# A change to a kernel

A Trainium2 kernel in raw Bass. Each change is traced through the code before it is run; then its result is given, and at the end why.

## The inputs

From the reference program:

~~~python
kernel_name = 'mk_hybrid_d1_jaxref_r8_40dc5c'
~~~

The reference program's inputs, by name, type and shape:

~~~text
L0_attn_a_x: float32 [2, 1024, 128]
L0_attn_a_W: float32 [384, 128]
L0_attn_a_b: float32 [384]
L0_attn_b_norm_w: float32 [128]
L0_attn_b_w_q: float32 [128, 1024]
L0_attn_b_w_k: float32 [128, 1024]
L0_attn_b_w_v: float32 [128, 1024]
L0_attn_b_w_out: float32 [1024, 128]
L0_attn_b_scorer_w: float32 [128, 1]
L0_attn_b_scorer_b: float32 [1]
L0_ffn_weight_q: int8 [128, 128]
L0_ffn_weight_scale: float32 [128]
L0_ffn_bias: float32 [128]
~~~

## The kernel

This version passes the check below. Parts that the changes do not touch are left out, as marked.

~~~python
from contextlib import ExitStack
import concourse.bass as bass
from concourse import mybir
F32 = mybir.dt.float32
BF16 = mybir.dt.bfloat16
I32 = mybir.dt.int32
U32 = mybir.dt.uint32
ALU = mybir.AluOpType
ACT = mybir.ActivationFunctionType
X = mybir.AxisListType.X
P = 128
BATCH, SEQ, DIM = 2, 1024, 128
TILES = SEQ // P
NT = BATCH * TILES
BANK = 512
HEADS_A, HD_A = 16, 8
QUAD = 4
# ... lines 18 to 23 left out
HEADS_B, HD_B = 16, 64
PAIRS = HEADS_B // 2
PICKED = 32
KEYS = P + PICKED
MAX_UNITS = []
# ... lines 29 to 33 left out
for _c in range(SEQ // BANK):
    for _j in range(4 * (_c + 1)):
        _lo = max(BANK * _c, P * _j)
        _w = BANK * (_c + 1) - _lo
        PROB_GROUPS.append((_c, _j, _lo, _w, max(1, min(QUAD, BANK // _w))))
PROB_UNITS = []
for _g, (_c, _j, _lo, _w, _n) in enumerate(PROB_GROUPS):
    PROB_UNITS += [(_g, h, _n) for h in range(0, QUAD, _n)]
NG, NU = len(PROB_GROUPS), len(PROB_UNITS)
DIAG = [_j * P >= BANK * _c for _c, _j, *_ in PROB_GROUPS]
UNITS_OF = [[u for u, x in enumerate(PROB_UNITS) if x[0] == g] for g in range(NG)]
MASKED = [u for u, x in enumerate(PROB_UNITS) if DIAG[x[0]]]
def order_of_step():
    cols = [(PROB_GROUPS[g][3]) * n for g, _, n in PROB_UNITS]
    total, at, items, done = sum(cols), 0, [], []
    for u, c in enumerate(cols):
# ... lines 50 to 52 left out
    for g in range(NG):
        items.append((done[UNITS_OF[g][-1]] + SCORE_LAG + WEIGH_LAG, 1, "weigh", g))
# ... lines 55 to 63 left out
STEP = order_of_step()
PROB_SLOTS = NU // 2
SCORE_BANKS = 3
def last_in_bank(u):
    bank = u % SCORE_BANKS
    if u >= SCORE_BANKS:
        return u - SCORE_BANKS
    return max(v for v in range(2 * NU) if v % SCORE_BANKS == bank) - 2 * NU
# ... lines 72 to 85 left out
def build(nc, x, w, b, norm_w, w_q, w_k, w_v, w_out, scorer_w, scorer_b, ffn_w, ffn_s, ffn_b, out):
# ... lines 87 to 91 left out
    with ExitStack() as whole:
        def keep(name, shape, dt):
            return whole.enter_context(nc.sbuf_tensor(name, shape, dt))
        PS = whole.enter_context(nc.psum_tensor("PS", [P, 8, BANK], F32))
# ... lines 96 to 105 left out
def project_a(nc, PS, xs, ident, identb, causal, xv, w, b, q_dram, k_dram, v_dram):
    with ExitStack() as ctx:
# ... lines 108 to 178 left out
        def _(dve):
# ... lines 180 to 184 left out
            for i in range(BATCH):
                for k in range(2):
                    dve.wait_ge(q_ready, 2 * i + k + 1)
                    dve.tensor_scalar(qk[:, 0, i, BANK * k:BANK * (k + 1)], PS[:, 5, :], bcol[:, 0:1],
# ... lines 189 to 204 left out
        def _(act):
# ... lines 206 to 213 left out
            for i in range(BATCH):
                for k in range(2):
                    act.wait_ge(hT_ready, 2 * i + k + 1)
                    act.activation(hT[:, i, BANK * k:BANK * (k + 1)], PS[:, 1 + 2 * i + k, :], ACT.Copy).then_inc(hT_copied, 1)
            for i in range(BATCH):
                for k in range(2):
                    act.wait_ge(k_ready, 2 * i + k + 1)
                    act.activation(qk[:, 1, i, BANK * k:BANK * (k + 1)], PS[:, 6, :], ACT.Identity,
# ... lines 222 to 229 left out
        def _(pe):
# ... lines 231 to 242 left out
            for i in range(BATCH):
                for k in range(2):
# ... lines 245 to 247 left out
                    pe.matmul(PS[:, 5, :], wT[:, 0], hT[:, i, BANK * k:BANK * (k + 1)], start=True, stop=True).then_inc(q_ready, 1)
                    pe.wait_ge(k_taken, n)
                    pe.matmul(PS[:, 6, :], wT[:, 1], hT[:, i, BANK * k:BANK * (k + 1)], start=True, stop=True).then_inc(k_ready, 1)
                    pe.wait_ge(v_taken, 4 * n)
                    for t in range(4):
                        mm = pe.matmul(PS[:, 7, P * t:P * (t + 1)], hT[:, i, BANK * k + P * t:BANK * k + P * (t + 1)], wT[:, 2],
# ... lines 254 to 270 left out
def attend_a(nc, PS, ident, identb, causal, q_dram, k_dram, v_dram, o_dram):
    with ExitStack() as ctx:
# ... lines 273 to 276 left out
        q1 = sb("q1", [P, 2, QUAD, SEQ], BF16)
        k1 = sb("k1", [P, 2, QUAD, SEQ], BF16)
# ... lines 279 to 281 left out
        probs = sb("probs", [P, PROB_SLOTS, BANK], F32)
        ob = sb("ob", [P, 2, BANK], F32)
# ... lines 284 to 293 left out
        scored, exped, masked, summed = sem("scored"), sem("exped"), sem("masked"), sem("summed")
# ... lines 295 to 313 left out
        def _(sp):
            for n in range(2):
                sp.sem_inc(o_out[n], 16 * START)
                sp.sem_inc(rows_loaded[n], 16 * START)
            sp.wait_ge(ones_made, 2)
            load_stacks(sp, 0, 0, q1, k1, max_loaded[0])
# ... lines 320 to 322 left out
            load_stacks(sp, 0, 1, q1, k1, max_loaded[1])
# ... lines 324 to 329 left out
            def step(i, par, more_max, more_prob):
                q = i * 2 + par
                if more_max:
                    sp.wait_ge(max_scored, q * MAX_SLOTS + MAX_SLOTS)
                    sp.sem_inc(sp_met, 1)
                    load_stacks(sp, i + 1, par, q1, k1, max_loaded[par])
                if more_prob:
                    sp.wait_ge(summed, q * NG + START)
                    sp.sem_inc(sp_met, 1)
                    load_stacks(sp, i + par, 1 - par, q2, k2, prob_loaded[1 - par])
                    load_v(sp, i + par, 1 - par)
                for c in range(2):
                    if c == 1 and more_prob:
                        load_rows(i + par, 1 - par)
                    sp.wait_ge(o_copied, q * 2 + c + 1 + START)
                    sp.sem_inc(sp_met, 1)
                    sp.dma_start(o_dram[par, bass.ds(i, 1), :, BANK * c:BANK * (c + 1)].rearrange("g p n -> p (g n)"),
                                 ob[:, c]).then_inc(o_out[c], 16)
            with sp.Fori(0, GROUPS - 1) as i:
                step(i, 0, True, True)
                step(i, 1, True, True)
            step(GROUPS - 1, 0, False, True)
            step(GROUPS - 1, 1, False, False)
# ... lines 353 to 355 left out
        def _(pool):
            for n, (buf, value) in enumerate(((q1, 0.0), (k1, 0.0), (q2, 0.0), (k2, 1.0))):
# ... lines 358 to 360 left out
            def step(i, par):
                for n, u in enumerate(MASKED):
                    g, h0, nh = PROB_UNITS[u]
                    w = PROB_GROUPS[g][3]
                    s = (NU * par + u) % PROB_SLOTS
                    pool.wait_ge(exped, i * (2 * NU) + NU * par + u + 1 + CREDIT)
                    pool.sem_inc(pool_met, 1)
                    v = probs[:, s, 0:nh * w].rearrange("p (h w) -> p h w", h=nh)[:, :, 0:P]
                    pool.affine_select(out=v, in_=v, compare_op=ALU.is_ge, fill=zero, base=0,
                                       pattern=[[0, nh], [1, P]], channel_multiplier=-1).then_inc(masked, 1)
            with pool.Fori(0, GROUPS - 1) as i:
                step(i, 0)
                step(i, 1)
            step(GROUPS - 1, 0)
            step(GROUPS - 1, 1)
        @block.vector
        def _(dve):
            dve.sem_inc(max_drained, MCREDIT)
            def maxima(i, par):
                q = i * 2 + par
                for k, (t, h0, nh) in enumerate(MAX_UNITS):
                    s = (MAX_SLOTS * par + k) % 2
                    w = P * (t + 1)
                    if w <= BANK:
                        per = min(nh, BANK // w) if t < 2 else 1
                        src = PS[:, 2 * s:2 * s + nh // per, 0:per * w]
                        src = src.rearrange("p b (h w) -> p (b h) w", w=w) if nh // per == 1 or per * w == BANK else src
# ... lines 388 to 390 left out
                    dve.tensor_reduce(neg[:, par, h0:h0 + nh, t], src, X, ALU.max, negate=True).then_inc(max_drained, 1)
# ... lines 392 to 405 left out
                dve.sem_inc(max_drained, 1)
# ... lines 407 to 412 left out
        def _(act):
            act.sem_inc(exped, CREDIT)
            act.sem_inc(o_copied, START)
            def step(i, par):
                q = i * 2 + par
                for u, (g, h0, nh) in enumerate(PROB_UNITS):
                    w = PROB_GROUPS[g][3]
                    at = NU * par + u
                    if at >= PROB_SLOTS:
                        act.wait_ge(summed, i * (2 * NG) + NG * ((at - PROB_SLOTS) // NU) + PROB_UNITS[(at - PROB_SLOTS) % NU][0] + 1 + START)
                    else:
                        act.wait_ge(summed, i * (2 * NG) + START)
                    act.wait_ge(scored, i * (2 * NU) + at + 1)
                    act.activation(probs[:, at % PROB_SLOTS, 0:nh * w], PS[:, 4 + at % SCORE_BANKS, 0:nh * w],
                                   ACT.Exp).then_inc(exped, 1)
                    if u == UNITS_OF[4][3]:
                        copy_out(i, par, 0)
                copy_out(i, par, 1)
# ... lines 431 to 435 left out
            with act.Fori(0, GROUPS - 1) as i:
                step(i, 0)
                step(i, 1)
            step(GROUPS - 1, 0)
            step(GROUPS - 1, 1)
        @block.tensor
        def _(pe):
            pe.sem_inc(summed, START)
            def maximum(i, par, k):
# ... lines 445 to 454 left out
                t, h0, nh = MAX_UNITS[k]
                w = P * (t + 1)
                for n in range(nh):
                    h = h0 + n
                    if w <= BANK:
                        per = BANK // w if t < 2 else 1
                        pieces = [(2 * s + n // per, (n % per) * w, 0, w)]
                    else:
                        pieces = [(2 * s, 0, 0, BANK), (2 * s + 1, 0, BANK, w - BANK)]
                    for bank, at, s0, ws in pieces:
                        last = s0 + ws == w
                        mm = pe.matmul(PS[:, bank, at:at + ws], q1[:, par, h, P * t:P * (t + 1)],
                                       k1[:, par, h, s0:s0 + ws], start=True, stop=not last)
                        if last:
                            mm = pe.matmul(PS[:, bank, at + ws - P:at + ws], identb[:], causal[:], start=False, stop=True)
                mm.then_inc(max_scored, 1)
            def score(i, par, u):
                g, h0, nh = PROB_UNITS[u]
# ... lines 473 to 477 left out
                pe.wait_ge(exped, i * (2 * NU) + last_in_bank(at) + 1 + CREDIT)
                for n in range(nh):
                    mm = pe.matmul(PS[:, 4 + at % SCORE_BANKS, n * w:(n + 1) * w], k2[:, par, h0 + n, P * j:P * (j + 1)],
                                   q2[:, par, h0 + n, lo:lo + w], start=True, stop=True)
                mm.then_inc(scored, 1)
            def weigh(i, par, g):
                q = i * 2 + par
                c, j, lo, w, per = PROB_GROUPS[g]
                last = UNITS_OF[g][-1]
                if DIAG[g]:
                    pe.wait_ge(masked, q * len(MASKED) + MASKED.index(last) + 1)
                else:
                    pe.wait_ge(exped, q * NU + last + 1 + CREDIT)
                if j == 0:
                    pe.wait_ge(o_copied, q * 2 + c + START)
                for h in range(QUAD):
                    u = UNITS_OF[g][h // per]
                    s = (NU * par + u) % PROB_SLOTS
                    mm = pe.matmul(PS[32 * h:32 * (h + 1), 7, lo - BANK * c:BANK], vb[:, par, j, h],
                                   probs[:, s, (h % per) * w:(h % per + 1) * w], start=j == 0, stop=j == 4 * c + 3)
                mm.then_inc(summed, 1)
            def step(i, par, ahead):
                i1, par1 = (i, 1) if par == 0 else (i + 1, 0)
                for what, n in STEP:
                    if what == "score":
                        score(i, par, n)
                    elif what == "weigh":
                        weigh(i, par, n)
                    elif ahead:
                        maximum(i1, par1, n)
            for k in range(MAX_SLOTS):
                maximum(0, 0, k)
            with pe.Fori(0, GROUPS - 1) as i:
                step(i, 0, True)
                step(i, 1, True)
            step(GROUPS - 1, 0, True)
            step(GROUPS - 1, 1, False)
def gather_a(nc, PS, xs, ident, o_dram):
    with ExitStack() as ctx:
# ... lines 517 to 542 left out
        def _(dve):
            for n in range(NT):
                bank = PS[:, n % 8, :].rearrange("p (h d) -> p h d", d=32)
                dve.wait_ge(turned, n + 1)
                dve.reciprocal(inv[:, n], bank[:, :, HD_A]).then_inc(inverted, 1)
                dve.wait_ge(inverted, n + 1)
                dve.tensor_tensor(y[:, n // TILES, n % TILES].rearrange("p (h d) -> p h d", d=HD_A), bank[:, :, 0:HD_A],
# ... lines 550 to 556 left out
def ffn(nc, PS, xs, identb, wq, ws, wb, out):
    with ExitStack() as ctx:
        def sb(name, shape, dt):
            return ctx.enter_context(nc.sbuf_tensor(name + ("_2" if out is not None else "_1"), shape, dt))
        def sem(name):
            return ctx.enter_context(nc.semaphore(name + ("_2" if out is not None else "_1")))
# ... lines 563 to 583 left out
        def _(sp):
            sp.dma_start(w64[:].rearrange("p c w -> p (c w)"), wq.bitcast(I32)).then_inc(w_in, 16)
            sp.dma_start(wsrow[:], over(ws[None], [P, P])).then_inc(w_in, 16)
            sp.dma_start(brow[:], over(wb[None], [P, P])).then_inc(w_in, 16)
            if out is not None:
# ... lines 589 to 654 left out
def attend_b(nc, PS, xs, ident, identb, causal, norm_w, w_q, w_k, w_v, w_out, scorer_w, scorer_b):
    with ExitStack() as ctx:
        def sb(name, shape, dt):
            return ctx.enter_context(nc.sbuf_tensor(name, shape, dt))
        wq = sb("wq", [P, HEADS_B * HD_B], F32)
        wk = sb("wk", [P, HEADS_B * HD_B], F32)
        wv = sb("wv", [P, HEADS_B * HD_B], F32)
# ... lines 662 to 666 left out
        pick_b(nc, PS, xs, ident, causal, norm_w, w_q, w_k, w_v, w_out, scorer_w, scorer_b, wq, wk, wv, wo, hT, masks, kT, vg)
        windows_b(nc, PS, xs, ident, identb, wq, wk, wv, wo, hT, masks, kT, vg)
def pick_b(nc, PS, xs, ident, causal, norm_w, w_q, w_k, w_v, w_out, scorer_w, scorer_b, wq, wk, wv, wo, hT, masks, kT, vg):
    with ExitStack() as ctx:
# ... lines 671 to 681 left out
        scores = sb("scores", [BATCH, SEQ], F32)
        left = sb("left", [BATCH, 2, SEQ], F32)
        top = sb("top", [BATCH, PICKED], F32)
        index = sb("index", [BATCH, PICKED], U32)
# ... lines 686 to 704 left out
        def _(sp):
# ... lines 706 to 710 left out
            for dst, src in ((wk, w_k), (wv, w_v), (wq, w_q)):
# ... lines 712 to 729 left out
        def _(dve):
# ... lines 731 to 742 left out
            chain(dve.tensor_scalar(scores[:], PS[0:BATCH, 4:6, :].rearrange("p b n -> p (b n)"), scb[:, 0:1], None, ALU.add))
            src = scores[:]
            for r in range(PICKED // 8):
                chain(dve.max(top[:, 8 * r:8 * r + 8], src))
                chain(dve.max_index(index[:, 8 * r:8 * r + 8], top[:, 8 * r:8 * r + 8], src))
# ... lines 748 to 750 left out
            dve.tensor_copy(indexf[:], index[:]).then_inc(indexed, 1)
# ... lines 752 to 771 left out
                        "p (g r d) -> p g r d", g=HEADS_B // 4, r=4)[:, :, r]
                    dve.tensor_copy(vg[32 * r:32 * (r + 1), i, :, r, 0:HD_B], src).then_inc(vg_copied, 1)
        @block.scalar
        def _(act):
            for i in range(BATCH):
                layer_norm_act(act, xc[:, i], sq[:, i], st[:, 2, i], i, centred, squared, varied, rooted)
                act.wait_ge(normed, i + 1)
                act.activation(sq[:, i], xn[:, i], ACT.Square).then_inc(squared2, 1)
                act.wait_ge(varied2, i + 1)
                act.activation(st2[:, 2, i], st2[:, 2, i], ACT.Sqrt).then_inc(rooted2, 1)
            act.wait_ge(s_in, 64)
            for i in range(BATCH):
                for k in range(2):
                    act.wait_ge(turned, 2 * i + k + 1)
                    act.activation(hT[:, i, BANK * k:BANK * (k + 1)], PS[:, 2 * i + k, :], ACT.Copy, scale=nw[:, 0:1]).then_inc(copied, 1)
            for i in range(BATCH):
                act.wait_ge(gathered, i + 1)
                act.activation(hg[:, i], over(PS[:, 7, PICKED * i:PICKED * (i + 1)][:, None], [P, 4, PICKED]), ACT.Copy,
                               scale=nw[:, 0:1]).then_inc(hg_copied, 1)
        @block.tensor
        def _(pe):
            for i in range(BATCH):
                pe.wait_ge(rmsed, i + 1)
                for t in range(TILES):
                    mm = pe.transpose(PS[:, 2 * i + t // 4, P * (t % 4):P * (t % 4 + 1)], hn[:, i, t], ident[:])
                    if t % 4 == 3:
                        mm.then_inc(turned, 1)
            pe.wait_ge(copied, 4)
            for k in range(2):
                for i in range(BATCH):
                    mm = pe.matmul(PS[0:BATCH, 4 + k, :], scw[:, i], hT[:, i, BANK * k:BANK * (k + 1)], start=i == 0, stop=i == BATCH - 1)
            mm.then_inc(scored, 1)
            pe.wait_ge(indexed, 1)
            pe.wait_ge(consts, 3)
            for i in range(BATCH):
                mm = pe.matmul(PS[:, 6, PICKED * i:PICKED * (i + 1)], rows[:, i], indexf[:], start=True, stop=True)
            mm.then_inc(spread, 1)
            for i in range(BATCH):
                pe.wait_ge(onehots, i + 1)
                if i:
                    pe.wait_ge(hg_copied, i)
                for t in range(TILES):
                    mm = pe.matmul(PS[:, 7, PICKED * i:PICKED * (i + 1)], hn[:, i, t], onehot[:, i, t], start=t == 0, stop=t == TILES - 1)
                mm.then_inc(gathered, 1)
            pe.wait_ge(hg_copied, BATCH)
            pe.wait_ge(w_in, 64)
            for r in range(PAIRS):
                mm = pe.matmul(PS[:, 0, BATCH * PICKED * r:BATCH * PICKED * (r + 1)], wk[:, P * r:P * (r + 1)], hg[:, :, 0], start=True, stop=True)
            mm.then_inc(kg_ready, 1)
            for i in range(BATCH):
                if i == 1:
                    pe.wait_ge(spread_copied, 1)
                for k in range(2):
                    mm = pe.matmul(PS[:, 2 + 2 * i + k, :], hg[:, i].rearrange("p r g -> p (r g)"), wv[:, BANK * k:BANK * (k + 1)],
                                   start=True, stop=True)
                mm.then_inc(vg_ready, 1)
def windows_b(nc, PS, xs, ident, identb, wq, wk, wv, wo, hT, masks, kT, vg):
    with ExitStack() as ctx:
        def sb(name, shape, dt):
            return ctx.enter_context(nc.sbuf_tensor(name, shape, dt))
        def sem(name):
            return ctx.enter_context(nc.semaphore(name))
        hw = sb("hw", [P, 2, P], F32)
        mw = sb("mw", [P, 2, KEYS], BF16)
        qT = sb("qT", [P, 2, PAIRS, P], F32)
        vw = sb("vw", [P, 2, HEADS_B, HD_B + 1], F32)
        nmax = sb("nmax", [P, 2, HEADS_B], F32)
        pr = sb("pr", [P, 2, HEADS_B, KEYS], F32)
        prg = sb("prg", [P, 2, HEADS_B, PICKED], F32)
        pT = sb("pT", [P, HEADS_B, P], F32)
        pgT = sb("pgT", [P, 4, P], F32)
        inv = sb("binv", [P, 2, HEADS_B], F32)
        o = sb("o", [P, HEADS_B, HD_B], F32)
        oT = sb("boT", [P, PAIRS, P], F32)
        h_in = [sem(f"h_in{i}") for i in range(2)]
        m_in = [sem(f"m_in{i}") for i in range(2)]
        v_ones = sem("v_ones")
        t_ready, t_taken = sem("t_ready"), sem("t_taken")
        s_ready, s_maxed, s_taken, exped = sem("s_ready"), sem("s_maxed"), sem("s_taken"), sem("bexped")
        o_ready, o_inv, o_taken = sem("o_ready"), sem("o_inv"), sem("o_taken")
# ... lines 852 to 869 stand in the diff
                sp.dma_start(hw[:, par], hT[:, par, bass.ds(i * P, P)]).then_inc(h_in[par], 16)
                sp.dma_start(mw[:, par], masks[:, par, bass.ds(i, 1)].rearrange("p o k -> p (o k)")).then_inc(m_in[par], 16)
            load(0, 0)
# ... lines 873 to 879 stand in the diff
                    load(i + 1, par)
            with sp.Fori(0, TILES - 1) as i:
                step(i)
        @block.gpsimd
        def _(pool):
            pool.memset(vw[:, :, :, HD_B:HD_B + 1], 1.0).then_inc(v_ones, 1)
# ... lines 886 to 892 stand in the diff
                per = nh // 2
                full = PS[:, s:s + 2, 0:KEYS * per].rearrange("p b (h k) -> p b h k", h=per)
# ... lines 895 to 902 stand in the diff
                                            ALU.subtract)
                ins.then_inc(s_taken, 1)
            def values(i, par, g):
                n = i * 2 + par
                bank = PS[:, 6 + (NO * par + g) % 2, 0:4 * (HD_B + 1)].rearrange("p (h d) -> p h d", h=4)
# ... lines 908 to 914 stand in the diff
            def output(i, par):
                n = i * 2 + par
# ... lines 917 to 951 stand in the diff
                elif name[0] == "v":
                    ins = act.activation(vw[:, par, 8 * k:8 * k + 8, 0:HD_B], bank.rearrange("p (h d) -> p h d", d=HD_B), ACT.Copy)
                elif name == "pg":
                    act.wait_ge(o_ready, n * NO + OC)
                    ins = act.activation(pgT[:], four, ACT.Copy)
                elif name[0] == "p":
                    ins = act.activation(pT[:, 4 * k:4 * k + 4], four, ACT.Copy)
# ... lines 959 to 1022 stand in the diff
                    for b in range(2):
                        lo = HD_B * b
                        pe.matmul(PS[:, s + b, KEYS * k:KEYS * (k + 1)], qT[lo:lo + HD_B, par, h0 // 2 + k],
                                  kT[lo:lo + HD_B, par, h0 // 2 + k], start=k == 0, stop=False, skip_group_check=True)
                for b in range(2):
                    mm = pe.matmul(PS[:, s + b, 0:KEYS * per], identb[:], over(mw[:, par][:, None], [P, per, KEYS]),
                                   start=False, stop=True, skip_group_check=True)
                mm.then_inc(s_ready, 1)
            def turn_probs(i, par, name):
                bank = item(i, par, name)
                if name == "pg":
                    pe.wait_ge(exped, (i * 2 + par) * 4 + 4)
                for r in range(4):
                    if name == "pg":
                        src = prg[:, par, 4 * r:4 * r + 4].rearrange("p h g -> p (h g)")
                    else:
                        src = pr[:, par, 4 * int(name[1]) + r, 0:P]
                    mm = pe.transpose(bank[:, P * r:P * (r + 1)], src, ident[:])
                mm.then_inc(t_ready, 1)
            def weigh(i, par, g):
                n = i * 2 + par
                bank = PS[:, 6 + (NO * par + g) % 2, 0:4 * (HD_B + 1)]
                pe.wait_ge(o_taken, n * NO + g - 1 + OC)
                pe.wait_ge(t_taken, t_index(i, par, f"p{g}") + 1)
                pe.matmul(bank, pgT[:, g], vg[:, par, g].rearrange("p h d -> p (h d)"), start=True, stop=False, skip_group_check=True)
                for r in range(4):
                    h = 4 * g + r
                    mm = pe.matmul(bank[:, (HD_B + 1) * r:(HD_B + 1) * (r + 1)], pT[:, h], vw[:, par, h], start=False, stop=r == 3,
                                   skip_group_check=True)
                mm.then_inc(o_ready, 1)
            def turn_values(i, par, k):
                n = i * 2 + par
                bank = item(i, par, f"o{k}")
                pe.wait_ge(o_taken, n * NO + 2 * k + 2 + OC)
                for r in range(4):
                    e = 2 * (4 * k + r)
                    mm = pe.transpose(bank[:, P * r:P * (r + 1)], o[:, e:e + 2].rearrange("p h d -> p (h d)"), ident[:])
                mm.then_inc(t_ready, 1)
            def output(i, par):
                n = i * 2 + par
                pe.wait_ge(t_taken, t_index(i, par, "o1") + 1)
                bank = PS[:, 6 + (NO * par + 4) % 2, 0:DIM]
                pe.wait_ge(o_taken, n * NO + 4 - 1 + OC)
# ... lines 1066 to 1101 stand in the diff
def kernel(**inputs):
    import numpy as _np
    import concourse.bacc as _bacc
    from concourse import mybir as _mybir
    from concourse.bass_utils import run_bass_kernel_spmd as _run
    nc = _bacc.Bacc("TRN2", target_bir_lowering=False, num_devices=1)
    arrays, args = {}, []
    for name in _INS:
        a = _np.ascontiguousarray(inputs[name])
        if a.dtype.kind in "iu":
            a = a.astype(_np.int64)
        arrays[f"in_{name}_dram"] = a
        args.append(nc.dram_tensor(f"in_{name}_dram", a.shape, _mybir.dt.from_np(a.dtype), kind="ExternalInput").ap())
    args.append(nc.dram_tensor("out_dram", (BATCH, SEQ, DIM), F32, kind="ExternalOutput").ap())
    build(nc, *args)
    return _run(nc, [arrays], core_ids=[0]).results[0]["out_dram"]
~~~

## The check

Each version is built for the chip and then run in the instruction-level simulator with its race detector on. The run must end, and the outputs must be finite and agree with the reference within bounds. A version can fail by a data race, a semaphore race, a deadlock, NaN or inf, wrong values, a read of memory that it has not written, or a refusal by the build. The simulator fills memory that was never written with NaN and refuses most reads of bytes that still belong to an earlier tile.

## Change 1, to the kernel above

~~~diff
--- before.py
+++ after.py
@@ -852,18 +852,22 @@
         sp_met = sem("bsp_met")
         block = ctx.enter_context(nc.Block())
         UNITS = [(0, 6), (6, 6), (12, 4)]
-        T = {"q0": 0, "q1": 1, "k0": 2, "k1": 3, "v0": 4, "v1": 5, "pg": 6, "p0": 7, "p1": 8, "p2": 9, "p3": 10, "o0": 11, "o1": 12}
-        NTI = len(T)
+        STEP = ["pg", "p0", "s0", "p1", "w0", "s1", "p2", "w1", "p3", "s2", "w2", "w3",
+                "q0", "q1", "o0", "k0", "k1", "o1", "v0", "v1", "out"]
+        PROJECTIONS = ["q0", "q1", "k0", "k1", "v0", "v1"]
+        ITEMS = [name for name in STEP if name[0] in "pqkv" or name in ("o0", "o1")]
+        LAST_ITEMS = [name for name in ITEMS if name not in PROJECTIONS]
+        NTI, T0 = len(ITEMS), 2 * len(PROJECTIONS)
         NO = 5
         OC = 2
-        TC = NTI - 6
-        def t_index(i, par, name, first=False):
-            n = (i * 2 + par) * NTI + T[name] + (TC if first else 0)
-            if T[name] < 6:
-                return n
-            return n + (NTI - 6 if isinstance(i, int) and (i, par) == (TILES - 1, 1) else NTI)
-        def t_bank(par, name, first=False):
-            return 4 + t_index(0, par, name, first) % 2
+        def last(i):
+            return isinstance(i, int) and i == TILES - 1
+        def t_index(i, par, name):
+            if last(i):
+                return T0 + (i * 2) * NTI + par * len(LAST_ITEMS) + LAST_ITEMS.index(name)
+            return T0 + (i * 2 + par) * NTI + ITEMS.index(name)
+        def bank_of(par, name, first):
+            return (t_index(0, par, name) if first is None else first) % 2
         @block.sync
         def _(sp):
             def load(i, par):
@@ -873,7 +877,7 @@
             load(0, 1)
             def step(i):
                 for par in range(2):
-                    sp.wait_ge(t_ready, (i * 2 + par + 1) * NTI)
+                    sp.wait_ge(t_ready, t_index(i, par, "pg") + 1)
                     sp.sem_inc(sp_met, 1)
                     sp.wait_ge(s_ready, (i * 2 + par) * 3 + 3)
                     sp.sem_inc(sp_met, 1)
@@ -886,7 +890,7 @@
         @block.vector
         def _(dve):
             dve.sem_inc(o_taken, OC)
-            def softmax(i, par, u):
+            def softmax(i, par, u, first=False):
                 n = (i * 2 + par) * 3 + u
                 h0, nh = UNITS[u]
                 s = 2 * ((3 * par + u) % 2)
@@ -895,8 +899,8 @@
                 mx = nmax[:, par, h0:h0 + nh].rearrange("p (h b) -> p b h", b=2)
                 dve.wait_ge(s_ready, n + 1)
                 dve.tensor_reduce(mx, full, X, ALU.max).then_inc(s_maxed, 1)
-                if u == 0:
-                    dve.wait_ge(t_ready, (i * 2 + par) * NTI)
+                if u == 0 and not first:
+                    dve.wait_ge(t_ready, T0 + (i * 2 + par - 1) * NTI)
                 dve.wait_ge(s_maxed, n + 1)
                 for b in range(2):
                     ins = dve.tensor_tensor(pr[:, par, h0 + b:h0 + nh:2], full[:, b], over(mx[:, b][:, :, None], [P, per, KEYS]),
@@ -908,7 +912,7 @@
                 dve.wait_ge(o_ready, n * NO + g + 1 + OC)
                 dve.reciprocal(inv[:, par, 4 * g:4 * g + 4], bank[:, :, HD_B]).then_inc(o_inv, 1)
                 if g == 0:
-                    dve.wait_ge(t_ready, n * NTI + NTI)
+                    dve.wait_ge(t_ready, t_index(i, par, "pg"))
                 dve.wait_ge(o_inv, n * 4 + g + 1)
                 dve.tensor_tensor(o[:, 4 * g:4 * g + 4], bank[:, :, 0:HD_B], over(inv[:, par, 4 * g:4 * g + 4, None], [P, 4, HD_B]),
                                   ALU.mult).then_inc(o_taken, 1)
@@ -917,35 +921,35 @@
                 tile = xs[:, par, bass.ds(i, 1)].rearrange("p o c -> p (o c)")
                 dve.wait_ge(o_ready, n * NO + NO + OC)
                 dve.tensor_tensor(tile, tile, PS[:, 6 + (NO * par + 4) % 2, 0:DIM], ALU.add).then_inc(o_taken, 1)
-            def step(i, par, ahead):
+            def step(i, par, ahead=True):
                 i1, par1 = (i, 1) if par == 0 else (i + 1, 0)
-                for g in range(4):
-                    values(i, par, g)
-                if ahead:
-                    softmax(i1, par1, 0)
-                    softmax(i1, par1, 1)
+                for name in ("s0", "w0", "s1", "w1", "s2", "w2", "w3"):
+                    if name[0] == "w":
+                        values(i, par, int(name[1]))
+                    elif ahead:
+                        softmax(i1, par1, int(name[1]))
                 output(i, par)
-                if ahead:
-                    softmax(i1, par1, 2)
             for u in range(3):
-                softmax(0, 0, u)
+                softmax(0, 0, u, first=True)
             with dve.Fori(0, TILES - 1) as i:
-                step(i, 0, True)
-                step(i, 1, True)
-            step(TILES - 1, 0, True)
-            step(TILES - 1, 1, False)
+                step(i, 0)
+                step(i, 1)
+            step(TILES - 1, 0)
+            step(TILES - 1, 1, ahead=False)
         @block.scalar
         def _(act):
-            act.sem_inc(t_taken, TC)
-            def take(i, par, name, first=False):
+            def take(i, par, name, first=None):
                 n = i * 2 + par
-                bank = PS[:, t_bank(par, name, first), :]
+                index = t_index(i, par, name) if first is None else first
+                bank = PS[:, 4 + bank_of(par, name, first), :]
                 four = bank.rearrange("p (r t) -> p r t", r=4)
-                act.wait_ge(t_ready, t_index(i, par, name, first) + 1)
+                act.wait_ge(t_ready, index + 1)
                 k = int(name[-1]) if name != "pg" else 0
+                if name == "q0" and first is None:
+                    act.wait_ge(s_ready, n * 3 + 3)
+                if name == "v0" and first is None:
+                    act.wait_ge(o_ready, n * NO + 4 + OC)
                 if name[0] == "q":
-                    if k == 0:
-                        act.wait_ge(s_ready, n * 3)
                     ins = act.activation(qT[:, par, 4 * k:4 * k + 4], four, ACT.Copy, scale=float(HD_B) ** -0.5)
                 elif name[0] == "k":
                     ins = act.activation(kT[:, par, 4 * k:4 * k + 4, 0:P], four, ACT.Copy)
@@ -959,64 +963,62 @@
                 else:
                     ins = act.activation(oT[:, 4 * k:4 * k + 4], four, ACT.Copy)
                 ins.then_inc(t_taken, 1)
-            def exponential(i, par, u):
-                n = (i * 2 + par) * 3 + u
+            def exponential(i, par, name):
+                u = 2 if name == "eg" else int(name[1])
                 h0, nh = UNITS[u]
-                act.wait_ge(s_taken, n + 1)
-                v = pr[:, par, h0:h0 + nh, 0:P]
-                act.activation(v, v, ACT.Exp).then_inc(exped, 1)
-                if u == 2:
+                act.wait_ge(s_taken, (i * 2 + par) * 3 + u + 1)
+                if name == "eg":
                     act.activation(prg[:, par], pr[:, par, :, P:KEYS], ACT.Exp).then_inc(exped, 1)
-            def step(i, par, ahead):
+                else:
+                    v = pr[:, par, h0:h0 + nh, 0:P]
+                    act.activation(v, v, ACT.Exp).then_inc(exped, 1)
+            ORDER = ["pg", "p0", "p1", "e0", "p2", "p3", "e1", "q0", "e2", "q1", "o0", "k0", "eg", "k1", "o1", "v0", "v1"]
+            def step(i, par, ahead=True):
                 i1, par1 = (i, 1) if par == 0 else (i + 1, 0)
-                if ahead:
-                    for name in ("q0", "q1", "k0", "k1", "v0", "v1"):
-                        take(i1, par1, name)
-                for name in ("pg", "p0", "p1", "p2", "p3"):
-                    take(i, par, name)
-                if ahead:
-                    exponential(i1, par1, 0)
-                    exponential(i1, par1, 1)
-                take(i, par, "o0")
-                take(i, par, "o1")
-                if ahead:
-                    exponential(i1, par1, 2)
-            for name in ("q0", "q1", "k0", "k1", "v0", "v1"):
-                take(0, 0, name, first=True)
-            for u in range(3):
-                exponential(0, 0, u)
+                for name in ORDER:
+                    if name[0] == "e":
+                        if ahead:
+                            exponential(i1, par1, name)
+                    elif name not in PROJECTIONS or not last(i):
+                        take(i, par, name)
+            for k, name in enumerate(PROJECTIONS):
+                take(0, 0, name, first=k)
+            exponential(0, 0, "e0")
+            exponential(0, 0, "e1")
+            for k, name in enumerate(PROJECTIONS):
+                take(0, 1, name, first=len(PROJECTIONS) + k)
+            exponential(0, 0, "e2")
+            exponential(0, 0, "eg")
             with act.Fori(0, TILES - 1) as i:
-                step(i, 0, True)
-                step(i, 1, True)
-            step(TILES - 1, 0, True)
-            step(TILES - 1, 1, False)
+                step(i, 0)
+                step(i, 1)
+            step(TILES - 1, 0)
+            step(TILES - 1, 1, ahead=False)
         @block.tensor
         def _(pe):
-            pe.sem_inc(t_ready, TC)
             pe.sem_inc(o_ready, OC)
-            def item(i, par, name, first=False):
-                pe.wait_ge(t_taken, t_index(i, par, name, first) - 1)
-                return PS[:, t_bank(par, name, first), :]
-            def project(i, par, first=False):
-                pe.wait_ge(h_in[par], (i + 1) * 16)
-                for name, w in (("q", wq), ("k", wk)):
-                    for k in range(2):
-                        bank = item(i, par, f"{name}{k}", first)
-                        for r in range(4):
-                            c = P * (4 * k + r)
-                            mm = pe.matmul(bank[:, P * r:P * (r + 1)], w[:, c:c + P], hw[:, par], start=True, stop=True)
-                        mm.then_inc(t_ready, 1)
-                for k in range(2):
-                    bank = item(i, par, f"v{k}", first)
-                    pe.matmul(bank, hw[:, par], wv[:, BANK * k:BANK * (k + 1)], start=True, stop=True).then_inc(t_ready, 1)
-            def scores(i, par, u, first=False, free=False):
+            def item(i, par, name, first=None):
+                if first is None or first >= 2:
+                    pe.wait_ge(t_taken, (t_index(i, par, name) if first is None else first) - 1)
+                return PS[:, 4 + bank_of(par, name, first), :]
+            def project(i, par, name, first=None):
+                bank, k = item(i, par, name, first), int(name[1])
+                if name[0] == "v":
+                    mm = pe.matmul(bank, hw[:, par], wv[:, BANK * k:BANK * (k + 1)], start=True, stop=True)
+                else:
+                    for r in range(4):
+                        c = P * (4 * k + r)
+                        mm = pe.matmul(bank[:, P * r:P * (r + 1)], (wq if name[0] == "q" else wk)[:, c:c + P], hw[:, par],
+                                       start=True, stop=True)
+                mm.then_inc(t_ready, 1)
+            def scores(i, par, u, first=False):
                 n = (i * 2 + par) * 3 + u
                 h0, nh = UNITS[u]
                 s = 2 * ((3 * par + u) % 2)
                 if u == 0:
-                    pe.wait_ge(t_taken, t_index(i, par, "k1", first) + 1)
+                    pe.wait_ge(t_taken, len(PROJECTIONS) if first else T0 + (i * 2 + par - 1) * NTI)
                     pe.wait_ge(m_in[par], (i + 1) * 16)
-                if not free:
+                if not (first and u < 2):
                     pe.wait_ge(s_taken, n - 1)
                 per = nh // 2
                 for k in range(per):
@@ -1066,36 +1068,39 @@
                 for r in range(PAIRS):
                     mm = pe.matmul(bank, oT[:, r], wo[:, r], start=r == 0, stop=r == PAIRS - 1)
                 mm.then_inc(o_ready, 1)
-            def step(i, par, ahead):
+            def step(i, par, ahead=True):
                 i1, par1 = (i, 1) if par == 0 else (i + 1, 0)
-                if ahead:
-                    project(i1, par1)
-                turn_probs(i, par, "pg")
-                turn_probs(i, par, "p0")
-                turn_probs(i, par, "p1")
-                weigh(i, par, 0)
-                turn_probs(i, par, "p2")
-                weigh(i, par, 1)
-                turn_probs(i, par, "p3")
-                weigh(i, par, 2)
-                weigh(i, par, 3)
-                if ahead:
-                    scores(i1, par1, 0)
-                    scores(i1, par1, 1)
-                turn_values(i, par, 0)
-                turn_values(i, par, 1)
-                output(i, par)
-                if ahead:
-                    scores(i1, par1, 2)
+                if not last(i):
+                    pe.wait_ge(h_in[par], (i + 2) * 16)
+                for name in STEP:
+                    if name[0] == "s":
+                        if ahead:
+                            scores(i1, par1, int(name[1]))
+                    elif name[0] == "w":
+                        weigh(i, par, int(name[1]))
+                    elif name[0] == "p":
+                        turn_probs(i, par, name)
+                    elif name == "out":
+                        output(i, par)
+                    elif name[0] == "o":
+                        turn_values(i, par, int(name[1]))
+                    elif not last(i):
+                        project(i, par, name)
             pe.wait_ge(v_ones, 1)
-            project(0, 0, first=True)
-            for u in range(3):
-                scores(0, 0, u, first=True, free=u < 2)
+            pe.wait_ge(h_in[0], 16)
+            for k, name in enumerate(PROJECTIONS):
+                project(0, 0, name, first=k)
+            scores(0, 0, 0, first=True)
+            scores(0, 0, 1, first=True)
+            pe.wait_ge(h_in[1], 16)
+            for k, name in enumerate(PROJECTIONS):
+                project(0, 1, name, first=len(PROJECTIONS) + k)
+            scores(0, 0, 2, first=True)
             with pe.Fori(0, TILES - 1) as i:
-                step(i, 0, True)
-                step(i, 1, True)
-            step(TILES - 1, 0, True)
-            step(TILES - 1, 1, False)
+                step(i, 0)
+                step(i, 1)
+            step(TILES - 1, 0)
+            step(TILES - 1, 1, ahead=False)
 _INS = ["L0_attn_a_x", "L0_attn_a_W", "L0_attn_a_b", "L0_attn_b_norm_w", "L0_attn_b_w_q", "L0_attn_b_w_k", "L0_attn_b_w_v",
         "L0_attn_b_w_out", "L0_attn_b_scorer_w", "L0_attn_b_scorer_b", "L0_ffn_weight_q", "L0_ffn_weight_scale",
         "L0_ffn_bias"]
~~~

### Trace

1. The hunks, in order.
   - Hunk 1: `T`, `TC` and `t_bank` go. `STEP`, `ITEMS`, `LAST_ITEMS`, `T0`, `last`, a new `t_index` and `bank_of` come in (numbering of `t_ready`/`t_taken`, PSUM banks 4 and 5).
   - Hunk 2: the sync queue's `t_ready` wait before it reloads `hw[:, par]` and `mw[:, par]`.
   - Hunks 3 to 5: the vector waits on `t_ready` before it writes `pr` and `o`.
   - Hunk 6: the vector step order.
   - Hunks 7 and 8: scalar `take` (writes `qT`, `kT`, `vw`, `pT`, `pgT`, `oT`), `exponential`, `ORDER` and the prologue. PE `item`, `project` and the waits of `scores`. Both initial `TC` increments go.
   - Hunk 9: the PE step, which now interleaves projections for (i+1, par) and waits on `h_in[par]` at its head, and the PE prologue.

2. The numbering. `ITEMS` is pg, p0, p1, p2, p3, q0, q1, o0, k0, k1, o1, v0, v1, so `NTI` = 13. `PROJECTIONS` has 6, so `T0` = 12, and `LAST_ITEMS` has 7.
   The prologue makes items 0 to 11: `project(0, 0, …, first=k)` and `project(0, 1, …, first=6+k)`. Step (0,0) starts at 12, step (0,1) at 25, step (1,0) at 38. In the last pair, step (7,0) starts at 12 + 182 = 194 and step (7,1) at 201.

3. Does the bank agree with the index in the last pair, where `bank_of` calls `t_index(0, …)` with the 13-entry list? For o0 the positions are 7 and 5, both odd. For o1 they are 10 and 6, both even. pg to p3 have the same positions. par adds 13 against 7, both odd. Consecutive items alternate banks, so `t_taken >= index - 1` covers the item two back. This is consistent.

4. The PE prologue. `pe.wait_ge(h_in[0], 16)` is met by `load(0, 0)`.
   Items 0 and 1 take no wait, item 2 waits `t_taken >= 1`, and item 5 waits for 4. `scores(0, 0, 0, first=True)` waits `t_taken >= 6`, so all of `qT[:, 0]` and `kT[:, 0]` is written. It uses banks 0 and 1, and unit 1 uses banks 2 and 3.
   `h_in[1] >= 16` comes from `load(0, 1)`. Item 6 waits `t_taken >= 5`, so bank 4 is free of item 4. Item 8 waits for 7, which the scalar queue gives after `e0` and `e1`. Those need `s_taken` 1 and 2, which come from units 0 and 1, already issued. Unit 2 reuses banks 0 and 1 behind `s_taken >= 1`. No cycle and no unguarded bank appears here.

5. Prologue on the other engines. Vector `softmax(0, 0, u, first=True)` skips the `t_ready` wait, and nothing has read `pr` before. Scalar `take(0, 1, …)` writes the par 1 halves while scores read par 0. `e2` and `eg` wait `s_taken >= 3` and bring `exped` to 4. The `v_ones` column is disjoint from the columns `take` writes in `vw`. At the end `t_ready` = 12, `t_taken` = 12 and `s_ready` = 3.

6. First trip of the PE loop, `step(0, 0)`. `last(i)` is `isinstance(i, int) and …`. The loop value of `pe.Fori` stands for trips 0 to 6 in one traced body, so it cannot be the Python integer 7, and the function gives false. The head therefore issues `pe.wait_ge(h_in[par], (i + 2) * 16)`, which is `h_in[0] >= 32`. Only afterwards does `for name in STEP` begin with `turn_probs(i, par, "pg")`.

7. Who raises `h_in[0]` to 32? The only increment is in `load`: `sp.dma_start(hw[:, par], …).then_inc(h_in[par], 16)`. `load(0, 0)` gives 16. The second is `load(i + 1, par)` in the sync step, behind `sp.wait_ge(t_ready, t_index(i, par, "pg") + 1)`. For i = 0 and par = 0 that is 12 + 0 + 1 = 13.

8. Can `t_ready` reach 13 otherwise? Its increments are the PE's `mm.then_inc(t_ready, 1)` in `project`, `turn_probs` and `turn_values`; the old `pe.sem_inc(t_ready, TC)` is removed. The prologue gives exactly 12. The thirteenth is the pg transpose of step (0,0), behind the head wait of step 6 on the same PE queue. A queue wait holds everything after it; the Trainium skill says PE pulls only LDWEIGHTS ahead, while matmuls keep program order, so the transpose cannot slip past.
   The cycle is: PE waits for `h_in[0]` = 32, and the sync queue waits for `t_ready` = 13. The values stay at 16 and 12.

9. Might the before-code suggest the count is off by one in this reading? Formerly PE projected (i1, par1), so the head needed only data loaded earlier. Now it projects one par-period further ahead, and the load it awaits is the one sp withholds until pg. All of the sync queue's lines are visible, and it has only two loads before the loop, `load(0, 0)` and `load(0, 1)`. The count stands.

10. Do the others break it? Vector in `step(0, 0)` first runs "s0", `softmax(0, 1, 0)`, and waits `s_ready >= 4`, which PE has not issued. Scalar waits `t_ready >= 13` for pg. Both only wait.

11. Remaining places, briefly.
   - The vector wait before `pr`, `T0 + (i * 2 + par - 1) * NTI`, for n = 2 is 25: all items of step 0, hence the last reader of `pr[:, 0]`.
   - `scores` for n = 2 waits `t_taken >= 25`, after the v1 of step (0,0), so `kT` and `qT` are ready.
   - `take` of q0 waits `s_ready >= 3n + 3`, after the scores that read `qT[:, par]`. v0 waits `o_ready >= 5n + 4 + OC`, after the four weighs that read `vw[:, par]`.
   - `values` with g = 0 waits for all items before pg, so `o` has been transposed.
   - These ranges guard well, but the run does not reach them.

12. Weighing. The prologue is ordered on the printed lines, so no race comes ahead of the stall. The stall is certain on every schedule: the PE's `h_in[0] >= 32` and the sync queue's `t_ready >= 13` each need what stands behind the other, on the first loop trip. The forecast is a deadlock.

Verdict before the run: it deadlocks (chance of passing: 2 in 100).

### Result

The version deadlocked.

~~~text
DeadlockException: Deadlock detected!
simulate(): machine quiescent with 6 timeline(s) still parked — deadlock:
  Core 0: PE waits for SP, SP waits for PE.
  The program has branches, so an instruction said to be still to come may never run.
  Core 0: PE is stuck at I-5419 (FusedRegOps, just before kernel.py:1042): h_in0 (Sem211) is 16 and must be >= 32. SP I-3984 (DMACopy, kernel.py:874) would add 16, but comes 4 instructions after I-3969, where SP is stuck.
  Core 0: SP is stuck at I-3969 (EventSemaphore): t_ready (Sem216) is 12 and must be >= 13. PE I-4619 (Matmult, kernel.py:1042) would add 1, but comes 5 instructions after I-5419, where PE is stuck; 39 more instructions would add to it.
  Core 0: ACT is stuck at I-5412 (FusedRegOps, just before kernel.py:960): t_ready (Sem216) is 12 and must be >= 13. PE I-4619 (Matmult, kernel.py:1042) would add 1, but comes 5 instructions after I-5419, where PE is stuck; 39 more instructions would add to it.
  Core 0: PL is stuck at I-5174 (EventSemaphore, just before kernel.py:617): barrier_Pool_Activation_PE_DVE_SP_gather (Sem96) is 0 and must be >= 4. SP I-5171 (Drain, just before kernel.py:585) would add 1, but comes 18 instructions after I-3969, where SP is stuck; 7 more instructions would add to it.
  Core 0: DVE is stuck at I-4057 (TensorReduce, kernel.py:901): s_ready (Sem218) is 3 and must be >= 4. PE I-4647 (Matmult, kernel.py:1030) would add 1, but comes 20 instructions after I-5419, where PE is stuck; 8 more instructions would add to it.
~~~

## Trying a fix

Step 8 has the cycle: PE stuck with `h_in0` 16 of 32, SP with `t_ready` 12 of 13. With SP's guard left as it is, the repair must let the pg transpose precede the `h_in` wait. Only `project` reads `hw`, so the wait belongs before q0; SP's guard on the reload stays.

~~~diff
--- before.py
+++ after.py
@@ -1071,6 +1071,4 @@
             def step(i, par, ahead=True):
                 i1, par1 = (i, 1) if par == 0 else (i + 1, 0)
-                if not last(i):
-                    pe.wait_ge(h_in[par], (i + 2) * 16)
                 for name in STEP:
                     if name[0] == "s":
@@ -1086,4 +1084,6 @@
                         turn_values(i, par, int(name[1]))
                     elif not last(i):
+                        if name == "q0":
+                            pe.wait_ge(h_in[par], (i + 2) * 16)
                         project(i, par, name)
             pe.wait_ge(v_ones, 1)
~~~

The pg transpose now brings `t_ready` to 13 and `s_ready` is already 3, so SP reloads `hw[:, 0]` and `h_in[0]` reaches 32 before q0. The last trip asks for 128, which eight loads give. Scores, weighs and softmax run in an order never yet simulated, so a hidden race is the risk; recounting their waits, the bank parity and the last pair finds none. Chance of passing: 90 in 100.

The patched version passed the check.

The run confirms that with the wait at q0 the loop ends, the values agree and the detectors report nothing in the simulated order (not run on a chip). The patch cures the fault and keeps the interleaved projections. It gives up only an early wait that guarded no access of `hw`. Dropping the `+ 1` from the sync queue's `t_ready` wait should cure it too, since the earlier items already cover the last reads of `hw[:, par]`; no run tested that.

## Why change 1 failed

The rule comes from the code: a wait must not stand ahead, on its own queue, of the instruction that its producer needs. Before the change, PE projected (i1, par1), and the count that released that load was reached in an earlier step, so a wait ahead of the projections was harmless. The cycle is in the program's own semaphore waits, so a chip would hang as well (not run).

The trace in hindsight. The forecast was right. Steps 6 to 8 decided it and hold, and the vector and scalar waits of step 10 are the ones in the message. Step 1 numbers the hunks wrongly: the diff has eight, not nine. The sixth holds the vector step order and the start of scalar `take`, the seventh the rest of the scalar queue and the PE helpers, and the eighth the PE step and prologue. This does not touch the forecast. The guards of step 11 were not reached by the failing run. The patched version keeps those lines, so its simulator run agrees with them, though that shows nothing about a chip.

To carry over. When a projection is moved a period further ahead and its load wait is hoisted to the step head, check what the loading queue waits for: if that increment comes only from an instruction behind the hoisted wait on the same queue, place the wait after that instruction and before the first use, or loosen the loading queue's wait where the earlier counts already cover the last reads.
